# A change to a kernel

A Trainium2 kernel in Tile for eight cores. Each change is traced through the code before it is run; then its result is given, and at the end why.

## The inputs

From the reference program:

~~~python
kernel_name = 'mk_early_fusion_d1_tok_img1024_r4_e52a6f'
~~~

The reference program's inputs, by name, type and shape, before any split over the cores:

~~~text
x: bfloat16 [32, 3, 64, 64]
txt: bfloat16 [32, 128, 256]
L0_tok_W: bfloat16 [256, 768]
L0_tok_b: bfloat16 [256]
L0_tok_pos_emb: bfloat16 [16, 256]
L0_attn_time_decay: bfloat16 [256]
L0_attn_time_first: bfloat16 [256]
L0_attn_time_mix: bfloat16 [256]
L0_attn_Wk: bfloat16 [256, 256]
L0_attn_Wv: bfloat16 [256, 256]
L0_attn_Wr: bfloat16 [256, 256]
L0_attn_Wo: bfloat16 [256, 256]
L0_ffn_w_gate: bfloat16 [768, 256]
L0_ffn_w_up: bfloat16 [768, 256]
L0_ffn_w_down: bfloat16 [256, 768]
~~~

## The kernel

This version passes the check below.

~~~python
from concourse import mybir
from concourse.dve_ops import TENSOR_TENSOR_REDUCE_ADD_MAX, TENSOR_TENSOR_REDUCE_MULT_MAX
from concourse.libnrt import CoreAddress, get_dma_mask_from_physical, logical_to_physical_core_id
F32 = mybir.dt.float32
BF16 = mybir.dt.bfloat16
I16 = mybir.dt.int16
U16 = mybir.dt.uint16
I32 = mybir.dt.int32
ACT = mybir.ActivationFunctionType
ALU = mybir.AluOpType
AX = mybir.AxisListType
ENG = mybir.EngineType
ALL = ("core_a", "core_b", "hbm")
GROUPS = [list(range(8))]
QMAX = 32767.0
NP = [128, 128, 128, 128, 64]
CHIP = 8
ARMS = 256
def input_shard_spec():
    return {
        "x": (ALL, None, None, None),
        "txt": (ALL, None, None),
        "L0_ffn_w_gate": (ALL, None),
        "L0_ffn_w_up": (ALL, None),
        "L0_ffn_w_down": (ALL, None),
    }
def kernel(tc, ins, outs):
    with tc.sbuf_pool(name="sb", bufs=1) as sb, tc.psum_pool(name="ps", bufs=1) as ps:
        with tc.manual_schedule(engines={ENG.PE, ENG.Activation, ENG.DVE, ENG.Pool, ENG.SP}):
            body(tc, ins, outs[0], sb, ps)
def body(tc, ins, out, sb, ps):
    nc = tc.nc
    V, S, G, T = nc.vector, nc.scalar, nc.gpsimd, nc.tensor
    x, txt = ins["x"], ins["txt"]
    def pair_f(n, bank):
        return ps.tile([128, 2, 512], F32, name=n, offset=bank * 2048)
    def bank_f(n, bank):
        return ps.tile([128, 512], F32, name=n, offset=bank * 2048)
    def bank_bf(n, bank):
        return ps.tile([128, 1024], BF16, name=n, offset=bank * 2048)
    wev = sb.tile([128, 8, 576], BF16, name="wev")
    evx = sb.tile([1, 8, 1], F32, name="evx")
    evf = sb.tile([1, 8, 4], F32, name="evf")
    fev = [sb.tile([128 if i < 4 else 64, 8, 256], BF16, name=f"fev{i}") for i in range(5)]
    txt_sb = sb.tile([128, 4, 256], BF16, name="txt_sb")
    x_sb = sb.tile([48, 1024], BF16, name="x_sb")
    wt_sb = sb.tile([128, 2, 768], BF16, name="wt_sb")
    pos_sb = sb.tile([16, 256], BF16, name="pos_sb")
    bias_sb = sb.tile([1, 256], BF16, name="bias_sb")
    par_sb = sb.tile([6, 128], BF16, name="par_sb")
    wa_sb = sb.tile([128, 4, 2, 256], BF16, name="wa_sb")
    wf_sb = sb.tile([128, 768], BF16, name="wf_sb")
    def load(dst, src):
        nc.sync.dma_start(out=dst, in_=src)
    def load_wa(i, n):
        load(wa_sb[:, i], ins[n][:, :].rearrange("(a p) c -> p a c", p=128))
    id_b = sb.tile([128, 128], BF16, name="id_b")
    G.memset(id_b[:], 0.0)
    G.affine_select(
        out=id_b[:], in_=id_b[:], compare_op=ALU.not_equal, fill=1.0, base=0,
        pattern=[[-1, 128]], channel_multiplier=1,
    )
    load(txt_sb[:], txt[:, :, :].rearrange("b p d -> p b d"))
    load(x_sb[:], x[:, :, :, :].rearrange("b c (y r) w -> (b c y) (r w)", r=16))
    load(wt_sb[:], ins["L0_tok_W"][:, :].rearrange("(a p) f -> p a f", p=128))
    for i, n in ((2, "L0_attn_time_mix"), (0, "L0_attn_time_decay"), (1, "L0_attn_time_first")):
        G.dma_start(out=par_sb[2 * i : 2 * i + 2, :], in_=ins[n][:].rearrange("(o p) -> o p", p=128))
    load_wa(0, "L0_attn_Wk")
    load(pos_sb[:], ins["L0_tok_pos_emb"][:, :])
    load(bias_sb[:], ins["L0_tok_b"][:].rearrange("(o d) -> o d", o=1))
    load_wa(1, "L0_attn_Wv")
    load_wa(2, "L0_attn_Wr")
    load(wf_sb[0:96, 0:256], ins["L0_ffn_w_gate"][:, :])
    load(wf_sb[0:96, 256:512], ins["L0_ffn_w_up"][:, :])
    load(wf_sb[96:128, :], ins["L0_ffn_w_down"][:, :])
    load_wa(3, "L0_attn_Wo")
    S.preload_act_table_set("natural_log_exp_and_others")
    def const(shape, dt, val, nm):
        t = sb.tile(shape, dt, name=nm)
        V.memset(t[:], val)
        return t
    ones_f = const([1, 128], F32, 1.0, "ones_f")
    ones_b = const([1, 64], BF16, 1.0, "ones_b")
    wz = const([128, 512], BF16, 0.0, "wz")
    def warm(nm, bank, n, rhs):
        pj = bank_f(f"warm_{nm}", bank)
        for _ in range(n):
            T.matmul(pj[:, 0 : rhs.shape[-1]], wz[:, 0:128], rhs, start=True, stop=True)
    warm("a", 7, 9, wz[:])
    epsk = const([128, 1], F32, 1e-16, "epsk")
    c60 = const([128, 1], F32, 60.0, "c60")
    c40 = const([128, 1], F32, 40.0, "c40")
    eps_sb = const([128, 1], F32, 1e-5, "eps_sb")
    xT = sb.tile([128, 2, 4, 145], BF16, name="xT")
    yk = sb.tile([128, 2, 4, 145], F32, name="yk")
    ykv = sb.tile([128, 2, 4, 145], F32, name="ykv")
    xn = sb.tile([128, 5, 256], F32, name="xn")
    xmx = const([128, 5], F32, 0.0, "xmx")
    for t in (xT, yk, ykv):
        V.memset(t[:, :, :, 0:1], 0.0)
    V.memset(wf_sb[0:96, 512:768], 0.0)
    id_f = sb.tile([128, 128], F32, name="id_f")
    G.tensor_copy(id_f[:], id_b[:])
    sel = sb.tile([16, 4, 16], BF16, name="sel")
    G.tensor_copy(sel[:], id_b[0:16, 0:16].unsqueeze(1).to_broadcast([16, 4, 16]))
    dec = sb.tile([128, 2, 4, 145], F32, name="dec")
    G.memset(dec[:], 1.0)
    G.memset(dec[:, :, :, 0:1], 0.0)
    class LN:
        def __init__(self, nm):
            self.mv = sb.tile([128, 5, 2], F32, name=f"mv_{nm}")
            self.st = sb.tile([128, 5, 6], F32, name=f"st_{nm}")
            self.rs = sb.tile([128, 5], F32, name=f"rs_{nm}")
            self.nb = sb.tile([128, 5], F32, name=f"nb_{nm}")
        def stats(self, i, ap):
            V.bn_stats(self.st[0 : NP[i], i, :], ap)
        def aggr(self, i):
            V.bn_aggr(self.mv[0 : NP[i], i, :], self.st[0 : NP[i], i, :])
        def rstd(self, a, b):
            n = NP[a]
            S.activation(self.rs[0:n, a:b], self.mv[0:n, a:b, 1], ACT.Ln, bias=eps_sb[0:n])
            S.activation(self.rs[0:n, a:b], self.rs[0:n, a:b], ACT.Exp, scale=-0.5)
        def nbias(self, a, b):
            n = NP[a]
            V.scalar_tensor_tensor(self.nb[0:n, a:b], self.mv[0:n, a:b, 0], -1.0, self.rs[0:n, a:b], ALU.mult, ALU.mult)
        def apply(self, eng, i, dst, ap):
            n = NP[i]
            if eng is S:
                S.activation(dst, ap, ACT.Identity, scale=self.rs[0:n, i : i + 1], bias=self.nb[0:n, i : i + 1])
            else:
                eng.tensor_scalar(dst, ap, self.rs[0:n, i : i + 1], self.nb[0:n, i : i + 1], ALU.mult, ALU.add)
    c7 = 1.0 / 7.0
    M = 12582912.0
    wmax = sb.tile([128, 24], F32, name="wmax")
    ws = sb.tile([128, 24], F32, name="ws")
    we = sb.tile([128, 24], F32, name="we")
    wd = sb.tile([128, 24], F32, name="wd")
    wr = sb.tile([128, 24], F32, name="wr")
    wq = sb.tile([128, 768], F32, name="wq")
    wqb = sb.tile([128, 768], BF16, name="wqb")
    def blk(t):
        return t[:].rearrange("p (n k) -> p n k", k=32)
    def bcol(t):
        return t[:].unsqueeze(2).to_broadcast([128, 24, 32])
    def dequant():
        V.tensor_reduce(wmax[:], blk(wf_sb), AX.X, ALU.max, apply_absolute_value=True)
        yield
        V.tensor_scalar_mul(ws[:], wmax[:], c7)
        yield
        for last in range(2):
            V.scalar_tensor_tensor(we[:], ws[:], 8.0, wmax[:], ALU.mult, ALU.subtract)
            yield
            V.tensor_tensor(we[:], ws[:], we[:], ALU.subtract)
            yield
            if not last:
                V.scalar_tensor_tensor(ws[:], we[:], c7, ws[:], ALU.mult, ALU.add)
                yield
        V.scalar_tensor_tensor(wd[:], wmax[:], -0.5714285714 * 2.0**-24, we[:], ALU.mult, ALU.is_gt)
        V.tensor_scalar_max(ws[:], ws[:], 1e-12)
        yield
        V.tensor_scalar(wd[:], wd[:], -(2.0**-15), 1.0, ALU.mult, ALU.add)
        V.reciprocal(wr[:], ws[:])
        yield
        V.tensor_tensor(wr[:], wr[:], wd[:], ALU.mult)
        yield
        V.tensor_tensor(blk(wq), blk(wf_sb), bcol(wr), ALU.mult)
        yield
        V.tensor_scalar(wq[:], wq[:], 192.0, M - 192.0, ALU.add, ALU.add)
        yield
        V.scalar_tensor_tensor(blk(wqb), blk(wq), -M, bcol(ws), ALU.add, ALU.mult)
    deq = dequant()
    ln1 = LN("a")
    xh = sb.tile([128, 5, 256], BF16, name="xh")
    for b in range(4):
        ln1.stats(b, txt_sb[:, b, :])
        if b:
            ln1.aggr(b - 1)
    xr = sb.tile([48, 4, 256], BF16, name="xr")
    V.tensor_copy(
        xr[:].rearrange("p n (y q) -> p n y q", q=16), x_sb[:].rearrange("p (y n q) -> p n y q", n=4, q=16)
    )
    ln1.aggr(3)
    ln1.rstd(0, 4)
    pxp = bank_bf("pxp", 6)
    for h in range(2):
        for nx in range(4):
            q = (h * 4 + nx) * 48
            T.transpose(pxp[:, q : q + 48], xr[:, nx, h * 128 : h * 128 + 128], id_b[0:48, 0:48])
    ptw = [bank_bf(f"ptw{h}", h) for h in range(2)]
    for half in range(2):
        for k in range(3):
            f = half * 3 + k
            for a in range(2):
                T.transpose(ptw[half][:, k * 256 + a * 128 : k * 256 + a * 128 + 128], wt_sb[:, a, f * 128 : f * 128 + 128], id_b[:])
    pp = bank_bf("pp", 5)
    T.transpose(pp[:, 0:6], par_sb[:], id_b[0:6, 0:6])
    def pta_transposes(c):
        pt = bank_bf(f"pta{c}", 2 + c)
        for i in range(3):
            for a in range(2):
                T.transpose(pt[:, i * 256 + a * 128 : i * 256 + a * 128 + 128], wa_sb[:, i, a, c * 128 : c * 128 + 128], id_b[:])
        return pt[:, 0:768].rearrange("p (i o) -> p i o", i=3)
    pT = sb.tile([128, 6, 64], BF16, name="pT")
    for c in range(3):
        for h in range(2):
            V.tensor_copy(
                pT[:, 2 * c + h, :].rearrange("p (b y n) -> p b y n", b=4, y=4),
                pxp[:, h * 192 : h * 192 + 192].rearrange("p (n b c y) -> p c b y n", n=4, b=4, c=3)[:, c],
            )
        if c == 0:
            ln1.nbias(0, 4)
    wtT = sb.tile([128, 6, 256], BF16, name="wtT")
    S.copy(wtT[:, 0:3, :], ptw[0][:, 0:768].rearrange("p (k o) -> p k o", k=3))
    V.tensor_copy(wtT[:, 3:6, :], ptw[1][:, 0:768].rearrange("p (k o) -> p k o", k=3))
    ln1.apply(S, 0, xh[:, 0, :], txt_sb[:, 0, :])
    for b in (1, 2, 3):
        ln1.apply(G, b, xh[:, b, :], txt_sb[:, b, :])
    par = sb.tile([128, 6], F32, name="par")
    V.tensor_copy(par[:], pp[:, 0:6])
    next(deq)
    tm = par[:, 4:6]
    tm1 = sb.tile([128, 2], F32, name="tm1")
    V.tensor_scalar(tm1[:], tm, -1.0, 1.0, ALU.mult, ALU.add)
    next(deq)
    wm = sb.tile([128, 2, 2, 3, 256], BF16, name="wm")
    def img_matmul(dst, stop):
        for f in range(6):
            T.matmul(dst, pT[:, f], wtT[:, f, :], start=(f == 0), stop=False)
        T.matmul(dst, sel[:].rearrange("p b n -> p (b n)"), pos_sb[:], start=False, stop=False)
        T.matmul(dst, ones_b[:], bias_sb[:], start=False, stop=stop)
    pta0 = pta_transposes(0)
    ph_img = bank_f("ph_img", 4)[0:64, 0:256]
    img_matmul(ph_img, True)
    pta1 = pta_transposes(1)
    S.activation(wm[:, 0, 0], pta0, ACT.Copy, scale=tm[:, 0:1])
    V.tensor_scalar_mul(wm[:, 0, 1], pta0, tm1[:, 0:1])
    next(deq)
    dec2 = sb.tile([128, 2], F32, name="dec2")
    fw = sb.tile([128, 2], F32, name="fw")
    S.activation(dec2[:], par[:, 0:2], ACT.Exp)
    S.activation(fw[:], par[:, 2:4], ACT.Exp)
    S.activation(dec2[:], dec2[:], ACT.Exp, scale=-1.0)
    for o in range(2):
        G.tensor_scalar(dec[:, o], dec[:, o], dec2[:, o : o + 1], 1.0, ALU.mult, ALU.mult)
    pxt = [bank_bf(f"pxt{o}", 6 + o) for o in range(2)]
    for b in (0, 1, 2, 3):
        for o in range(2):
            T.transpose(pxt[o][:, b * 144 + 16 : b * 144 + 144], xh[:, b, o * 128 : o * 128 + 128], id_b[:])
    warm("b", 5, 8, wz[:])
    ln1.stats(4, ph_img)
    next(deq)
    ln1.aggr(4)
    next(deq)
    ln1.rstd(4, 5)
    V.tensor_scalar_mul(wm[:, 1, 1], pta1, tm1[:, 1:2])
    next(deq)
    ln1.nbias(4, 5)
    next(deq)
    V.tensor_scalar_mul(wm[:, 1, 0], pta1, tm[:, 1:2])
    next(deq)
    ln1.apply(S, 4, xh[0:64, 4, :], ph_img)
    for o in range(2):
        T.transpose(
            pxt[o][:, 0:576].rearrange("p (b t) -> p b t", b=4)[:, :, 0:16],
            xh[0:64, 4, o * 128 : o * 128 + 128], id_b[0:64, 0:64],
        )
    for o in range(2):
        (V.tensor_copy if o else S.copy)(xT[:, o, :, 1:145], pxt[o][:, 0:576].rearrange("p (b t) -> p b t", b=4))
    for _ in range(4):
        next(deq)
    gsb = sb.tile([128, 6, 576], F32, name="gsb")
    usb = sb.tile([128, 6, 576], F32, name="usb")
    def part(t, k):
        return t[:, 2 * k : 2 * k + 2, :].rearrange("p o (b t) -> p o b t", b=4)
    zk, den, er = part(gsb, 0), part(gsb, 1), part(gsb, 2)
    num, man, ex = part(usb, 0), part(usb, 1), part(usb, 2)
    sk = sb.tile([128, 2, 4, 145], F32, name="sk")
    skv = sb.tile([128, 2, 4, 145], F32, name="skv")
    rw = sb.tile([128, 2, 4, 144], BF16, name="rw")
    rwi = sb.tile([128, 2, 4, 16], BF16, name="rwi")
    def fl(ap):
        return ap.rearrange("p b t -> p (b t)")
    def bt(pt):
        return pt[:, :, 0:288].rearrange("p a (c t) -> p a c t", c=2)
    def b4(ap):
        return ap.rearrange("p (a c) t -> p a c t", a=2)
    def kvr(nm, i, o, bank):
        pt = pair_f(f"{nm}{o}", bank)
        for hf in range(2):
            for c in range(2):
                for s in range(2):
                    T.matmul(
                        pt[:, hf, 0:288], wm[:, c, s, i, o * 128 : o * 128 + 128],
                        xT[:, c, 2 * hf : 2 * hf + 2, 1 - s : 145 - s], start=(c == 0 and s == 0), stop=(c == 1 and s == 1),
                    )
        return pt
    def y_(o):
        return yk[:, o, :, 1:145]
    def yv_(o):
        return ykv[:, o, :, 1:145]
    def scan(dst, src, o):
        V.tensor_tensor_scan(fl(dst[:, o]), fl(dec[:, o]), fl(src[:, o]), 0.0, ALU.mult, ALU.add)
    def exp_min(dst, tmp, pt, o, sgn, cl):
        S.activation(b4(tmp[:, o]), bt(pt), ACT.Relu, scale=-sgn, bias=cl[:])
        S.activation(dst, tmp[:, o], ACT.Exp, scale=-1.0, bias=cl[:])
    def den_scale(o):
        S.activation(den[:, o], y_(o), ACT.Identity, scale=fw[:, o : o + 1], bias=epsk[:])
    def den_add(o):
        G.tensor_tensor(den[:, o], den[:, o], sk[:, o, :, 0:144], ALU.add)
    def split_bits(o):
        di, mi, ei = den[:, o].bitcast(I32), man[:, o].bitcast(I32), ex[:, o].bitcast(I32)
        V.tensor_scalar(mi, di, 0x007FFFFF, 0x3F800000, ALU.bitwise_and, ALU.bitwise_or)
        V.tensor_scalar(ei, di, 0x7F800000, 0x7F800000, ALU.bitwise_and, ALU.bitwise_xor)
    def sig_den(o):
        V.scalar_tensor_tensor(man[:, o], er[:, o], 1.0, man[:, o], ALU.add, ALU.mult)
        S.activation(man[:, o], man[:, o], ACT.Ln)
        S.activation(man[:, o], man[:, o], ACT.Exp, scale=-1.0)
    pk0 = kvr("pk", 0, 0, 0)
    pk1 = kvr("pk", 0, 1, 2)
    pv0 = kvr("pv", 1, 0, 4)
    exp_min(y_(0), zk, pk0, 0, 1.0, c60)
    den_scale(0)
    exp_min(y_(1), zk, pk1, 1, 1.0, c60)
    den_scale(1)
    for _ in deq:
        pass
    scan(sk, yk, 0)
    scan(sk, yk, 1)
    V.tensor_tensor(b4(yv_(0)), b4(y_(0)), bt(pv0), ALU.mult)
    den_add(0)
    den_add(1)
    pr0 = kvr("pr", 2, 0, 6)
    pv1 = kvr("pv", 1, 1, 0)
    pr1 = kvr("pr", 2, 1, 2)
    exp_min(er[:, 0], zk, pr0, 0, -1.0, c40)
    exp_min(er[:, 1], zk, pr1, 1, -1.0, c40)
    woT = sb.tile([128, 2, 256], BF16, name="woT")
    pto = bank_bf("pto", 4)
    for c in range(2):
        for a in range(2):
            T.transpose(pto[:, c * 256 + a * 128 : c * 256 + a * 128 + 128], wa_sb[:, 3, a, c * 128 : c * 128 + 128], id_b[:])
    S.activation(woT[:], pto[:, 0:512].rearrange("p (c o) -> p c o", c=2), ACT.Copy, scale=0.5)
    pw = bank_bf("pw", 5)
    for h in range(2):
        T.transpose(pw[:, h * 96 : h * 96 + 96], wqb[0:96, h * 128 : h * 128 + 128], id_b[0:96, 0:96])
        T.transpose(pw[:, 192 + h * 96 : 288 + h * 96], wqb[0:96, 256 + h * 128 : 384 + h * 128], id_b[0:96, 0:96])
    for c in range(6):
        T.transpose(pw[:, 384 + c * 32 : 416 + c * 32], wqb[96:128, c * 128 : c * 128 + 128], id_b[96:128, 96:128])
    wmine = sb.tile([128, 576], BF16, name="wmine")
    S.copy(wmine[:], pw[:, 0:576])
    split_bits(0)
    sig_den(0)
    S.activation(num[:, 0], yv_(0), ACT.Copy, scale=fw[:, 0:1])
    scan(skv, ykv, 0)
    V.tensor_tensor(b4(yv_(1)), b4(y_(1)), bt(pv1), ALU.mult)
    split_bits(1)
    sig_den(1)
    scan(skv, ykv, 1)
    G.tensor_tensor(man[:, 0], man[:, 0], ex[:, 0], ALU.mult)
    G.tensor_tensor(num[:, 0], num[:, 0], skv[:, 0, :, 0:144], ALU.add)
    G.tensor_tensor(rw[:, 0], num[:, 0], man[:, 0], ALU.mult)
    G.tensor_copy(rwi[:, 0], rw[:, 0, :, 0:16])
    V.tensor_tensor(man[:, 1], man[:, 1], ex[:, 1], ALU.mult)
    V.scalar_tensor_tensor(num[:, 1], yv_(1), fw[:, 1:2], skv[:, 1, :, 0:144], ALU.mult, ALU.add)
    V.tensor_tensor(rw[:, 1], num[:, 1], man[:, 1], ALU.mult)
    V.tensor_copy(rwi[:, 1], rw[:, 1, :, 0:16])
    with tc.collective(
        replica_groups=GROUPS, shared_outs=[wev[:], evx[:], evf[:]] + [f[:, 1:8, :] for f in fev], sems=9
    ) as cc:
        def bcast(k, dst, src, pat):
            inc = cc.remote_dma_broadcast_einops(dst, src, remote_sem=cc.sems[k], repeat=pat)
            cc.wait_inc(cc.sems[k], inc, acquire=[dst])
        bcast(0, wev[:], wmine[:], "R p f -> S p R f")
        wgu = sb.tile([128, 2, 2, 768], BF16, name="wgu")
        for t in range(2):
            for h in range(2):
                G.tensor_copy(
                    wgu[:, t, h, :].rearrange("p (r i) -> p r i", r=8),
                    wev[:, :, t * 192 + h * 96 : t * 192 + h * 96 + 96],
                )
        ln2 = LN("b")
        hm = sb.tile([128, 5, 256], F32, name="hm")
        hp = [bank_f(f"ph{i}", (2, 3, 6, 7, 1)[i])[0 : NP[i], 0:256] for i in range(5)]
        V.memset(ln2.mv[:], 1.0)
        def wo_half(i, o):
            lhs = rw[:, o, i, 16:144] if i < 4 else rwi[:, o].rearrange("p b n -> p (b n)")
            T.matmul(hp[i], lhs, woT[:, o, :], start=False, stop=(o == 1))
        for i in range(4):
            T.matmul(hp[i], id_b[:], txt_sb[:, i, :], start=True, stop=False)
        img_matmul(hp[4], False)
        warm("c", 0, 8, wz[:])
        for i in range(5):
            wo_half(i, 0)
        for i in range(5):
            wo_half(i, 1)
        def ln2_apply(a, b):
            ln2.rstd(a, b)
        def ln2_max(a, b):
            for j in range(a, b):
                V.tensor_reduce(xmx[0 : NP[j], j : j + 1], xn[0 : NP[j], j, :], AX.X, ALU.max, apply_absolute_value=True)
        ln2.stats(0, hp[0])
        ln2.stats(1, hp[1])
        ln2.aggr(0)
        ln2.aggr(1)
        ln2_apply(0, 2)
        ln2.stats(2, hp[2])
        ln2.stats(3, hp[3])
        ln2.nbias(0, 2)
        ln2.stats(4, hp[4])
        for i in (2, 3, 4):
            ln2.aggr(i)
        ln2.apply(S, 0, xn[:, 0, :], hp[0])
        ln2_apply(2, 5)
        ln2.apply(V, 1, xn[:, 1, :], hp[1])
        ln2_max(0, 1)
        ln2.nbias(2, 5)
        ln2.apply(S, 2, xn[:, 2, :], hp[2])
        ln2.apply(S, 4, xn[0:64, 4, :], hp[4])
        ln2.apply(V, 3, xn[:, 3, :], hp[3])
        ln2_max(1, 2)
        ln2_max(3, 4)
        ln2_max(2, 3)
        ln2_max(4, 5)
        xmax = sb.tile([128, 1], F32, name="xmax")
        V.tensor_reduce(xmax[:], xmx[:], AX.X, ALU.max)
        def chip_max(loc, k, nm, slot, ev, banks, between=None):
            pm = bank_f(f"cm_{nm}", banks[0])
            T.transpose(pm[0:k, 0:128], loc, id_f[:])
            mine = sb.tile([k, 1], F32, name=f"mine_{nm}")
            V.tensor_reduce(mine[:], pm[0:k, 0:128], AX.X, ALU.max)
            bcast(slot, ev[:], mine[:], "R p f -> S f R p")
            if between is not None:
                between()
            pq = bank_f(f"cq_{nm}", banks[1])
            T.matmul(pq[:, 0 : 8 * k], ones_f[:], ev[:].rearrange("o r k -> o (r k)"), start=True, stop=True)
            red = sb.tile([128, k], F32, name=f"red_{nm}")
            V.tensor_reduce(red[:], pq[:, 0 : 8 * k].rearrange("p (r k) -> p k r", r=8), AX.X, ALU.max)
            return red
        dum = sb.tile([128, 1], F32, name="dum")
        S.activation(dum[:], xmx[:, 4:5], ACT.Sigmoid)
        for i in range(5):
            S.copy(hm[0 : NP[i], i, :], hp[i])
        gx = chip_max(xmax[:], 1, "x", 1, evx, (5, 5), lambda: warm("x0", 0, 3, wz[:]))
        sx = sb.tile([128, 1], F32, name="sx")
        V.tensor_scalar(sx[:], gx[:], 1.0 / QMAX, 1e-12, ALU.mult, ALU.max)
        ix = sb.tile([128, 1], F32, name="ix")
        V.reciprocal(ix[:], sx[:])
        xi = sb.tile([128, 5, 256], I16, name="xi")
        xb = sb.tile([128, 5, 256], BF16, name="xb")
        pxt2 = [bank_bf(f"pxt2{o}", 4 + o) for o in range(2)]
        x2 = sb.tile([128, 2, 576], BF16, name="x2")
        for i in range(5):
            n = NP[i]
            if i == 0:
                warm("x1", 0, 3, wz[:])
            if i in (2, 4):
                S.activation(xi[0:n, i], xn[0:n, i], ACT.Copy, scale=ix[0:n])
            elif i == 3:
                G.tensor_scalar(xi[0:n, i], xn[0:n, i], ix[0:n], 1.0, ALU.mult, ALU.mult)
            else:
                V.tensor_scalar_mul(xi[0:n, i], xn[0:n, i], ix[0:n])
            V.tensor_copy(xb[0:n, i], xi[0:n, i])
            for o in range(2):
                T.transpose(pxt2[o][:, i * 128 : i * 128 + n], xb[0:n, i, o * 128 : o * 128 + 128], id_b[0:n, 0:n])
            if i in (0, 4):
                warm(f"x2{i}", 0, 1 if i == 0 else 3, wz[:, 0:256])
        S.copy(x2[:, 0, :], pxt2[0][:, 0:576])
        V.tensor_copy(x2[:, 1, :], pxt2[1][:, 0:576])
        def gu_matmul(pt, t, c):
            for hf in range(2):
                for h in range(2):
                    T.matmul(
                        pt[:, hf, 0:288], wgu[:, t, h, c * 128 : c * 128 + 128],
                        x2[:, h, hf * 288 : hf * 288 + 288], start=(h == 0), stop=(h == 1),
                    )
        ga = sb.tile([128, 6, 576], F32, name="ga")
        ua = sb.tile([128, 6, 576], F32, name="ua")
        sga = sb.tile([128, 3, 576], F32, name="sga")
        dm = [
            t[:].rearrange("p o b t -> p (o b t)")[:, j * 576 : j * 576 + 576] for t in (sk, skv) for j in range(2)
        ]
        mx = sb.tile([128, 4, 6], F32, name="mx")
        def a2(ap):
            return ap.rearrange("p (a t) -> p a t", a=2)
        def mulmax(out_, a, b, m):
            V.tensor_tensor_reduce(out=out_, in0=a, in1=b, scale=1.0, scalar=0.0, op0=ALU.mult, op1=ALU.max, accum_out=m)
        def absmax(q, c):
            V.tensor_reduce(mx[:, q, c : c + 1], (ga, ua)[q][:, c], AX.X, ALU.max)
        def pair_sub(q, c, j):
            t = (ga, ua)[q]
            G.tensor_tensor(dm[j], t[:, c - 1], t[:, c], ALU.subtract)
        def pair_relu(eng, j):
            if eng is S:
                S.activation(dm[j], dm[j], ACT.Relu)
            else:
                eng.tensor_scalar(dm[j], dm[j], 0.0, 1.0, ALU.max, ALU.mult)
        def pair_max(q, c, j):
            V.tensor_tensor_reduce(
                out=dm[j], in0=dm[j], in1=(ga, ua)[q][:, c], scale=1.0, scalar=0.0, op0=ALU.add, op1=ALU.max,
                accum_out=mx[:, q, c : c + 1],
            )
        V.memset(mx[:], 0.0)
        pus = {}
        def copy_u(c):
            S.activation(a2(usb[:, c]), pus[c][:, :, 0:288], ACT.Copy, scale=sx[:])
        for c in range(6):
            pg, pu = pair_f(f"pg{c}", 4 * (c % 2)), pair_f(f"pu{c}", 4 * (c % 2) + 2)
            s_ = sga[:, c % 3]
            if c >= 3:
                pus[c] = pu
            gu_matmul(pg, 0, c)
            gu_matmul(pu, 1, c)
            S.activation(a2(ga[:, c]), pg[:, :, 0:288], ACT.Abs, scale=sx[:])
            if c in (3, 5):
                pair_relu(S, c - 3)
            S.activation(a2(s_), pg[:, :, 0:288], ACT.Sigmoid, scale=sx[:])
            S.activation(a2(ua[:, c]), pu[:, :, 0:288], ACT.Abs, scale=sx[:])
            if c == 2:
                pair_sub(0, 2, 0)
                pair_sub(1, 2, 1)
                pair_relu(G, 1)
            if c == 4:
                copy_u(3)
                pair_sub(0, 4, 2)
                pair_sub(1, 4, 3)
            if c == 5:
                pair_relu(S, 3)
            if c in (0, 5):
                absmax(0, c)
            if c in (3, 5):
                pair_max(0, c - 1, c - 3)
            mulmax(s_, s_, ga[:, c], mx[:, 2, c : c + 1])
            if c == 4:
                pair_max(1, 2, 1)
            if c in (0, 5):
                absmax(1, c)
            mulmax(s_, s_, ua[:, c], mx[:, 3, c : c + 1])
        pair_max(1, 4, 3)
        mxl = sb.tile([128, 4], F32, name="mxl")
        V.tensor_reduce(mxl[:], mx[:], AX.X, ALU.max)
        def again(c):
            pus[c] = pair_f(f"pu{c}b", (2, 6)[c % 2])
            gu_matmul(pus[c], 1, c)
            copy_u(c)
        copy_u(4)
        copy_u(5)
        warm("u", 4, 5, wz[:])
        again(0)
        order = (4, 0, 1, 2, 3)
        def gate_tile(k):
            i = order[k]
            n = NP[i]
            pt = pair_f(f"pq{i}", (4, 2, 6)[k % 3])
            for c in range(6):
                for h in range(2):
                    T.matmul(
                        pt[:, c // 4, (c % 4) * 128 : (c % 4) * 128 + n], wgu[:, 0, h, c * 128 : c * 128 + 128],
                        x2[:, h, i * 128 : i * 128 + n], start=(h == 0), stop=(h == 1),
                    )
            return pt[:].rearrange("p a f -> p (a f)").rearrange("p (c t) -> p c t", t=128)[:, 0:6, 0:n]
        pgs = {}
        def first_tiles():
            again(1)
            again(2)
            pgs[0] = gate_tile(0)
        gm = chip_max(mxl[:], 4, "f", 2, evf, (0, 1), first_tiles)
        pgs[1] = gate_tile(1)
        pgs[2] = gate_tile(2)
        sc = sb.tile([128, 4], F32, name="sc")
        isc = sb.tile([128, 4], F32, name="isc")
        mm4 = sb.tile([128, 4], F32, name="mm4")
        V.tensor_scalar(sc[:], gm[:], 1.0 / QMAX, 1e-12, ALU.mult, ALU.max)
        V.reciprocal(isc[:], sc[:])
        V.tensor_scalar_mul(mm4[:, 0:1], isc[:, 0:1], sx[:])
        V.scalar_tensor_tensor(mm4[:, 2:3], sc[:, 0:1], 1.0 / 65536.0, isc[:, 2:3], ALU.mult, ALU.mult)
        V.scalar_tensor_tensor(mm4[:, 3:4], sc[:, 2:3], sc[:, 1:2], isc[:, 3:4], ALU.mult, ALU.mult)
        gq = sb.tile([128, 6, 576], I16, name="gq")
        uq = sb.tile([128, 6, 576], I16, name="uq")
        sq = sb.tile([128, 6, 576], U16, name="sq")
        ob = sb.tile([128, 6, 576], BF16, name="ob")
        sg = gsb
        fin = [fev[i][:, 0, :] for i in range(5)]
        ov = out[:, :, :].rearrange("(r b) t d -> b t r d", b=4)
        def sl(i):
            return slice(i * 128, i * 128 + NP[i])
        def quant_g(k):
            s = sl(order[k])
            if k == 1:
                V.tensor_scalar_mul(gq[:, :, s], pgs[k], mm4[:, 0:1])
            else:
                S.activation(gq[:, :, s], pgs[k], ACT.Copy, scale=mm4[:, 0:1])
            S.activation(sg[:, :, s], gq[:, :, s], ACT.Sigmoid, scale=sc[:, 0:1])
        def quant_u(k):
            s = sl(order[k])
            G.tensor_scalar(uq[:, :, s], usb[:, :, s], isc[:, 1:2], 1.0, ALU.mult, ALU.mult)
        def quant_s(i):
            s = sl(i)
            if i == order[0]:
                V.tensor_scalar(sq[:, :, s], sg[:, :, s], 65536.0, 1.0, ALU.mult, ALU.mult)
            else:
                G.tensor_scalar(sq[:, :, s], sg[:, :, s], 65536.0, 1.0, ALU.mult, ALU.mult)
        def mul_s(i):
            s = sl(i)
            V.scalar_tensor_tensor(gq[:, :, s], gq[:, :, s], mm4[:, 2:3], sq[:, :, s], ALU.mult, ALU.mult)
        def mul_u(i):
            s = sl(i)
            V.scalar_tensor_tensor(gq[:, :, s], gq[:, :, s], mm4[:, 3:4], uq[:, :, s], ALU.mult, ALU.mult)
        def to_b(i):
            s = sl(i)
            (S.copy if i in order[1:4] else V.tensor_copy)(ob[:, :, s], gq[:, :, s])
        pds = {}
        fo = sb.tile([128, 256], F32, name="fo")
        def down(i):
            n, s = NP[i], sl(i)
            pds[i] = bank_f(f"pd{i}", i % 2)
            for c in range(6):
                T.matmul(pds[i][0:n, 0:256], ob[:, c, s], wev[:, :, 384 + c * 32 : 416 + c * 32], start=(c == 0), stop=(c == 5))
        def finish(i):
            n = NP[i]
            if i in order[0:3]:
                S.activation(fo[0:n], pds[i][0:n, 0:256], ACT.Copy, scale=sc[0:n, 3:4])
                G.tensor_tensor(fin[i], fo[0:n], hm[0:n, i, :], ALU.add)
            else:
                V.scalar_tensor_tensor(fin[i], pds[i][0:n, 0:256], sc[0:n, 3:4], hm[0:n, i, :], ALU.mult, ALU.add)
        def send(i):
            n = NP[i]
            for arm in tc.SwitchCoreId([ENG.Pool, ENG.SP], n=ARMS):
                me, rank = int(arm) % 128, arm.logical % CHIP
                first = arm.logical - rank
                phys = [logical_to_physical_core_id(first + q, arm.node_id_4) for q in range(CHIP)]
                to = CoreAddress.from_physical(phys[0])
                if rank:
                    mask = get_dma_mask_from_physical(me, phys[0])
                    cc.remote_dma(
                        fev[i][:, rank, :], fin[i], remote_sem=cc.sems[3 + i], local_sem=cc.sems[8],
                        pid=to.pnc, routing_id=to.rid, dma_engine_mask=mask,
                    )
                    if i == order[-1]:
                        cc.wait_inc(cc.sems[8], 5 * mask.bit_count(), acquire_for_writing=fin, block_collective=True)
                else:
                    due = sum(get_dma_mask_from_physical(p, phys[0]).bit_count() for p in phys[1:])
                    cc.wait_inc(cc.sems[3 + i], due, acquire=[fev[i][:, 1:8, :]])
                    if i < 4:
                        load(ov[i, 16:144], fev[i][:])
                    else:
                        for b in range(4):
                            load(ov[b, 0:16], fev[i][16 * b : 16 * b + 16])
        quant_u(0)
        quant_g(0)
        quant_g(1)
        for k in range(5 + 3):
            if 2 <= k < 5:
                quant_g(k)
            if k < 5:
                if k + 1 < 5:
                    quant_u(k + 1)
                quant_s(order[k])
            if 1 <= k <= 2:
                pgs[k + 2] = gate_tile(k + 2)
            if 1 <= k <= 5:
                mul_s(order[k - 1])
            if 2 <= k <= 6:
                to_b(order[k - 2])
                down(order[k - 2])
            if 1 <= k <= 5:
                mul_u(order[k - 1])
            if 3 <= k:
                finish(order[k - 3])
                send(order[k - 3])
~~~

## The check

Each version is built for the chip and then run in the instruction-level simulator with its race detector on. The run must end, and the outputs must be finite and agree with the reference within bounds. A version can fail by a data race, a semaphore race, a deadlock, NaN or inf, wrong values, a read of memory that it has not written, or a refusal by the build. The simulator fills memory that was never written with NaN and refuses most reads of bytes that still belong to an earlier tile. Tile gives a tile its slot at its first write; tiles of one tag take their slots in the order in which the code first writes them, while other ready work may be reordered; a deadlock over slots is found when the kernel is built. The race detector takes semaphore waits and drains, with what follows from them, as order. Queue order serves between TensorE's matmuls and transposes, except in the row-tile case below; on another engine it does not order a compute instruction's write after an earlier compute instruction's read, whatever the distance. It also counts as data races, when nothing orders them, two engines on one PSUM bank and 32-partition quadrant, reads included; two matmuls from different row tiles of one tiling mode into one bank and quadrant; and two Pool instructions in which different Q7 cores both read or both write the same 16 partitions, the cores being counted from each operand's start partition. A wait on an engine's compute instruction covers its earlier compute instructions. Most reads of SBUF or PSUM bytes last written under another tensor's name are refused, padding included.

## Change 1, to the kernel above

~~~diff
--- before.py
+++ after.py
@@ -365,7 +365,7 @@
     V.tensor_tensor(rw[:, 1], num[:, 1], man[:, 1], ALU.mult)
     V.tensor_copy(rwi[:, 1], rw[:, 1, :, 0:16])
     with tc.collective(
-        replica_groups=GROUPS, shared_outs=[wev[:], evx[:], evf[:]] + [f[:, 1:8, :] for f in fev], sems=9
+        replica_groups=GROUPS, shared_outs=[wev[:], evx[:], evf[:]] + [f[:, 1:8, :] for f in fev], sems=10
     ) as cc:
         def bcast(k, dst, src, pat):
             inc = cc.remote_dma_broadcast_einops(dst, src, remote_sem=cc.sems[k], repeat=pat)
@@ -602,28 +602,37 @@
         def mul_s(i):
             s = sl(i)
             V.scalar_tensor_tensor(gq[:, :, s], gq[:, :, s], mm4[:, 2:3], sq[:, :, s], ALU.mult, ALU.mult)
-        def mul_u(i):
-            s = sl(i)
+        parts = [(i, 0, NP[i]) for i in order[:4]] + [(order[4], 0, 64), (order[4], 64, 128)]
+        def ps_(k):
+            i, a, b = parts[k]
+            return slice(i * 128 + a, i * 128 + b)
+        def mul_u(k):
+            s = ps_(k)
             V.scalar_tensor_tensor(gq[:, :, s], gq[:, :, s], mm4[:, 3:4], uq[:, :, s], ALU.mult, ALU.mult)
-        def to_b(i):
-            s = sl(i)
-            (S.copy if i in order[1:4] else V.tensor_copy)(ob[:, :, s], gq[:, :, s])
+        def to_b(k):
+            s = ps_(k)
+            (S.copy if 1 <= k <= 3 else V.tensor_copy)(ob[:, :, s], gq[:, :, s])
         pds = {}
         fo = sb.tile([128, 256], F32, name="fo")
-        def down(i):
-            n, s = NP[i], sl(i)
-            pds[i] = bank_f(f"pd{i}", i % 2)
+        def down(k):
+            i, a, b = parts[k]
+            pds[k] = bank_f(f"pd{k}", k % 2)
             for c in range(6):
-                T.matmul(pds[i][0:n, 0:256], ob[:, c, s], wev[:, :, 384 + c * 32 : 416 + c * 32], start=(c == 0), stop=(c == 5))
-        def finish(i):
-            n = NP[i]
-            if i in order[0:3]:
-                S.activation(fo[0:n], pds[i][0:n, 0:256], ACT.Copy, scale=sc[0:n, 3:4])
-                G.tensor_tensor(fin[i], fo[0:n], hm[0:n, i, :], ALU.add)
+                T.matmul(
+                    pds[k][0:b, 0:256], ob[:, c, i * 128 : i * 128 + b], wev[:, :, 384 + c * 32 : 416 + c * 32],
+                    start=(c == 0), stop=(c == 5),
+                )
+        def finish(k):
+            i, a, b = parts[k]
+            if k < 3:
+                S.activation(fo[a:b], pds[k][a:b, 0:256], ACT.Copy, scale=sc[a:b, 3:4])
+                G.tensor_tensor(fin[i], fo[a:b], hm[a:b, i, :], ALU.add)
             else:
-                V.scalar_tensor_tensor(fin[i], pds[i][0:n, 0:256], sc[0:n, 3:4], hm[0:n, i, :], ALU.mult, ALU.add)
-        def send(i):
-            n = NP[i]
+                V.scalar_tensor_tensor(
+                    fin[i][a:b], pds[k][a:b, 0:256], sc[a:b, 3:4], hm[a:b, i, :], ALU.mult, ALU.add
+                )
+        def send(k):
+            i, a, b = parts[k]
             for arm in tc.SwitchCoreId([ENG.Pool, ENG.SP], n=ARMS):
                 me, rank = int(arm) % 128, arm.logical % CHIP
                 first = arm.logical - rank
@@ -632,23 +641,23 @@
                 if rank:
                     mask = get_dma_mask_from_physical(me, phys[0])
                     cc.remote_dma(
-                        fev[i][:, rank, :], fin[i], remote_sem=cc.sems[3 + i], local_sem=cc.sems[8],
+                        fev[i][a:b, rank, :], fin[i][a:b], remote_sem=cc.sems[3 + k], local_sem=cc.sems[9],
                         pid=to.pnc, routing_id=to.rid, dma_engine_mask=mask,
                     )
-                    if i == order[-1]:
-                        cc.wait_inc(cc.sems[8], 5 * mask.bit_count(), acquire_for_writing=fin, block_collective=True)
+                    if k == 5:
+                        cc.wait_inc(cc.sems[9], 6 * mask.bit_count(), acquire_for_writing=fin, block_collective=True)
                 else:
                     due = sum(get_dma_mask_from_physical(p, phys[0]).bit_count() for p in phys[1:])
-                    cc.wait_inc(cc.sems[3 + i], due, acquire=[fev[i][:, 1:8, :]])
+                    cc.wait_inc(cc.sems[3 + k], due, acquire=[fev[i][a:b, 1:8, :]])
                     if i < 4:
-                        load(ov[i, 16:144], fev[i][:])
+                        load(ov[i, 16 + a : 16 + b], fev[i][a:b])
                     else:
                         for b in range(4):
                             load(ov[b, 0:16], fev[i][16 * b : 16 * b + 16])
         quant_u(0)
         quant_g(0)
         quant_g(1)
-        for k in range(5 + 3):
+        for k in range(5 + 4):
             if 2 <= k < 5:
                 quant_g(k)
             if k < 5:
@@ -659,11 +668,13 @@
                 pgs[k + 2] = gate_tile(k + 2)
             if 1 <= k <= 5:
                 mul_s(order[k - 1])
-            if 2 <= k <= 6:
-                to_b(order[k - 2])
-                down(order[k - 2])
-            if 1 <= k <= 5:
-                mul_u(order[k - 1])
+            if 2 <= k <= 7:
+                to_b(k - 2)
+                down(k - 2)
+                if 3 <= k <= 5:
+                    warm(f"d{k}", 4, 4, wz[:])
+            if 1 <= k <= 6:
+                mul_u(k - 1)
             if 3 <= k:
-                finish(order[k - 3])
-                send(order[k - 3])
+                finish(k - 3)
+                send(k - 3)
~~~

### Trace

**1. The hunks in order.**
- `sems=9` becomes `sems=10`.
- `parts` splits the last tile, giving `[(4,0,64),(0,0,128),(1,0,128),(2,0,128),(3,0,64),(3,64,128)]`, since `order = (4, 0, 1, 2, 3)`. `ps_` yields token slices of `gq`, `uq` and `ob`.
- `mul_u`, `to_b`, `down` and `finish` are indexed by part. `pd{k}` goes to PSUM bank `k % 2`, where it was `i % 2`.
- `send` unpacks `i, a, b = parts[k]`. It sends `fev[i][a:b, rank, :]`, signals `cc.sems[3 + k]` remotely and `cc.sems[9]` locally, and expects `6 * mask.bit_count()`.
- The rank 0 arm acquires and stores `a:b` rows. The tile 4 branch keeps `for b in range(4)`.
- The final loop runs to 8, and `warm(f"d{k}", 4, 4, wz[:])` is added in bank 4.

**2. Semaphore indices.** Indices 0, 1 and 2 serve `wev`, `evx` and `evf`. Parts 0 to 5 use 3 to 8, and the local one is 9, so ten are needed and ten are given. Each rank other than 0 sends six parts, each adding `mask.bit_count()` to `sems[9]`, and the single wait at `k == 5` asks for six. The counts agree.

**3. Loop trips.**
- k=1: `mul_s(4)`, `mul_u(0)`.
- k=2: `mul_s(0)`, `to_b(0)`, `down(0)`, `mul_u(1)`.
- k=3: `finish(0)` and `send(0)` follow `down(1)`.
- k=5: `mul_s(order[4])` handles all of tile 3, `to_b(3)` and `down(3)` run, then `mul_u(4)` covers columns 384:448.
- k=6: `to_b(4)` reads 384:448, `down(4)` runs, `mul_u(5)` covers 448:512.
- k=7: `to_b(5)`, `down(5)`, `finish(4)`.
- k=8: `finish(5)`, `send(5)`.

Every part goes once through `mul_u`, `to_b`, `down` and `finish`, the two halves of tile 3 after `quant_u(4)` and `quant_s(3)` at k=3 and k=4. The schedule closes.

**4. Operands of the half tiles.** `down(4)` writes `pds[4][0:64]` from `ob[:, c, 384:448]`. `down(5)` writes `pds[5][0:128]` from `ob[:, c, 384:512]`, whose halves come from `to_b(4)` and `to_b(5)`. Could partition 64 be a bad start for `finish(5)`? The PSUM input, `sc[64:128]`, `hm[64:128, 3, :]` and `fin[3][64:128]` all start at partition 64, and only one tensor input lies in PSUM. The Trainium skill's PSUM page limits PSUM tensor inputs to one and its VectorE page warns about two SBUF tensor inputs in different quadrants; neither limit is crossed. Legal.

**5. Banks of `pd`.** Parts use banks 0,1,0,1,0,1. `down(2)` at k=4 takes bank 0 after `finish(0)` at k=3, and `down(5)` at k=7 takes bank 1 after `finish(3)` at k=6. Each new tile is therefore written after its predecessor's last read in program order, and Tile supplies the wait for the overlapping release. No collision follows.

**6. The added `warm` in bank 4.** `gate_tile(3)` occupies banks 4 and 5, from `(4, 2, 6)[3 % 3]`. Its only PSUM reader is the first activation of `quant_g(3)`, emitted at the start of trip k=3. `warm("d3")` comes later in the same trip, so its tile waits for that read. `gate_tile(4)` uses banks 2 and 3. `wz` is a zeroed tile and nobody reads the result. TensorE waiting on an already issued ScalarE instruction makes no cycle. Closed.

**7. The names inside `send`.** Does `b` hold the part's end for every arm? The unpacking `i, a, b = parts[k]` stands before `for arm in tc.SwitchCoreId(...)`, so it runs once per call, while the arm bodies are traced one after another. In the `else` arm with `i == 4`:

`for b in range(4): load(ov[b, 0:16], fev[i][16 * b : 16 * b + 16])`

This rebinds the same local `b`. After the first rank 0 arm of `send(0)`, `b` is 3 and is not restored. The removed version had `n = NP[i]` and no bound named `b`, so the loop variable was harmless there.

**8. Following arms of `send(0)` by hand.** Before any rank 0 arm, `a:b` is `0:64`. The first rank 0 arm acquires `fev[4][0:64, 1:8, :]`, loads four 16-row blocks and leaves `b = 3`. The next rank 1 arm then traces

`cc.remote_dma(fev[i][a:b, rank, :], fin[i][a:b], ...)`

as `fev[4][0:3, 1, :]` from `fin[4][0:3]`. The same holds for the arms of ranks 2 to 7 that follow, and for every later chip. A later rank 0 arm acquires only `fev[4][0:3, 1:8, :]` yet still loads all 64 rows. Other parts escape, because `i < 4` takes the `load(ov[i, 16 + a : 16 + b], ...)` branch.

Could arm order spare the run? Only ranks whose arm precedes the first rank 0 arm send 64 rows. The mapping behind `arm.logical` is not printed, but all seven senders would have to precede it.

**9. What rank 0 then reads.** `due` counts mask bits, not rows, so as printed the wait asks for the same total as for a full transfer. How `remote_dma` spreads three rows over the masked engines is left out. If the wait is met, rows `3:64` of the `fev[4]` slots whose senders are traced with `b` at 3 have no other writer: `finish(0)` writes only slot 0, through `fin[4]`, and the collective's other writes go to `wev`, `evx`, `evf` or other `fev` tiles. `fev[4]` has its own name and no shared tag, so those rows of those slots are never written and hold the simulator's NaN. The four loads copy them to `out` at image tokens 0 to 15 for the ranks of those slots. For batch 0, rows 3 to 15 are missing, and for batches 1 to 3 all sixteen.

**10. Remaining send paths.** For k=4 and k=5 the destination rows are `0:64` and `64:128` of `fev[3]`, with separate semaphores 7 and 8. Rank 0 stores `ov[3, 16:80]` and `ov[3, 80:144]`, which are disjoint. `send(1)` to `send(5)` unpack anew, so the stale `b` does not carry over between calls.

**11. Weighing.** Schedule, banks, semaphores and operands hold. The shadowed `b` shortens tile 4's transfers in the arms traced after it to three rows, independent of timing. The expected outcome is NaN in the output for image tokens of the other ranks. The same fault could instead be named at the load as a read of unwritten memory. A refusal or stall over the three-row transfer is less likely and rests on unprinted code.

Verdict before the run: it produces NaN or inf (chance of passing: 4 in 100).

### Result

The version read memory that it had not written, or went out of bounds.

~~~text
concourse.bass_interp.WorkerFailure: Worker process crashed during simulation: 1 (exit code 1)
Worker 1 raised RuntimeError: Attempt to read data for sbuf tensor fev4_109 (id: 13) accessed memory that's partially uninitialized
~~~

## Trying a fix

Steps 7 to 9 found this fault. The message's `fev4_109` (id 13) is the tile `fev4`, of whose received rows `3:64` the arms traced once `b` is 3 write nothing. The report comes from worker 1. The block loop needs a name of its own, so that every arm keeps `0:64`.

~~~diff
--- before.py
+++ after.py
@@ -653,6 +653,6 @@
                         load(ov[i, 16 + a : 16 + b], fev[i][a:b])
                     else:
-                        for b in range(4):
-                            load(ov[b, 0:16], fev[i][16 * b : 16 * b + 16])
+                        for j in range(4):
+                            load(ov[j, 0:16], fev[i][16 * j : 16 * j + 16])
         quant_u(0)
         quant_g(0)
~~~

With `j` as the loop's name, `a:b` stays `0:64` through all arms of `send(0)`, so the sends, the acquire and the four loads cover the same rows. The patch adds no count and no space. What remains is a fault that the first one hid, perhaps in the half transfers starting at partition 64 or in the overlap of `warm` with bank 4. The recount of both found none, so a pass is likely. Chance of passing: 88 in 100.

The patched version passed the check.

The run confirms that renaming the loop variable to `j` cures the fault: the six-part split, the half tiles and the added `warm` pass the check with nothing else changed. It adds no wait and gives up no overlap and no part of the change. Renaming the part's end in `send`, or fixing its slice before the arms, would serve equally. The patched version was not run on a chip.

## Why change 1 failed

The deciding rule is Python's function-local scope, seen in the code: `send` unpacks the part's bounds once, and all arms of `tc.SwitchCoreId` are then traced in that one scope. Before the change the same loop variable was harmless, because `send` moved whole tiles, `fev[i][:, rank, :]` from `fin[i]`. A chip would be harmed: the code stores unsent rows into `out` (not run).

The trace in hindsight. The cause was right, the named symptom was not. Steps 7 and 8 decided it.

Step 9 is false in "The four loads copy them to `out`": the simulator refused the read, so no NaN reached an output. Step 11's "expected outcome is NaN in the output" is false likewise; its less favoured alternative, "a read of unwritten memory", is what was reported.

Recounting confirms six parts, semaphores 3 to 8 plus 9, and the missing rows of step 9: 3 to 15 of the first block and all 16 of the other three. Step 8 rested on the unprinted arm order, step 9 on how three rows meet the semaphore count. The patched version, with only the variable renamed, passed, which settles the doubts about banks, `warm` and half tiles in the simulator.

To carry over. When a local name set before per-core arms is used inside them, check every assignment and inner loop in those arms for rebinding it, because the arms are traced one after another in a single Python scope.
